# A change to a kernel

A Trainium2 kernel in raw Bass. Each change is traced through the code before it is run; then its result is given, and at the end why.

## The inputs

The reference program's inputs, by name, type and shape:

~~~text
L0_attn_x: float32 [1, 2048, 512]
L0_attn_W_DQ: float32 [128, 512]
L0_attn_W_UQ: float32 [2048, 128]
L0_attn_W_QR: float32 [1024, 128]
L0_attn_W_DKV: float32 [128, 512]
L0_attn_W_UK: float32 [2048, 128]
L0_attn_W_UV: float32 [2048, 128]
L0_attn_W_KR: float32 [64, 512]
L0_attn_W_O: float32 [512, 2048]
L0_ffn_weight: float32 [512, 512]
L0_ffn_lora_A: float32 [8, 16, 512]
L0_ffn_lora_B: float32 [8, 512, 16]
L0_ffn_router_w: float32 [8, 512]
~~~

## The kernel

This version passes the check below. Parts that the changes do not touch are left out, as marked.

~~~python
from contextlib import ExitStack
import concourse.bass as bass
from concourse import mybir
from concourse.alu_op_type import AluOpType as ALU
ACT = mybir.ActivationFunctionType
AX = mybir.AxisListType
F32 = mybir.dt.float32
F32R = mybir.dt.float32r
P = 128
SEQ = 2048
DIM = 512
KC = DIM // P
TILES = SEQ // P
HEADS = 16
LAT = 128
ROT = 64
HALF = ROT // 2
EXPERTS, RANK = 8, 16
ER = EXPERTS * RANK
# ... lines 20 to 26 left out
GROUPS = TILES // GROUP
GT = GROUP * P
# ... lines 29 to 37 left out
COUPLES = TILES // 2
CT = 2 * P
UNITS = 2 * COUPLES
UHEADS = HEADS // 2
HQ = UHEADS * CT
HW = HQ // 2
HH = UHEADS // 2
SK = 4 * P
SV = 2 * P
# ... lines 47 to 52 left out
EDGE = 56
def homes(nc, ctx, side, words, sets):
    made = []
    for tensors in sets:
        with ExitStack() as lent:
            made.append([lent.enter_context(nc.sbuf_tensor(name, [P, width], dt, side=side)) for name, width, dt in tensors])
    ctx.enter_context(nc.sbuf_tensor("home_of_" + sets[0][0][0], [P, words], F32, side=side))
    return made
class Persistent:
    def __init__(self, nc, ctx):
        def sb(name, shape, dt):
            return ctx.enter_context(nc.sbuf_tensor(name, shape, dt))
        self.ones = sb("ones", [P, 32], F32)
        ((self.cos, self.sin, self.qr_h, self.qr_l), (self.wo_first,),
         (self.rows_h, self.rows_l, self.scale, self.x_in)) = homes(nc, ctx, "left", 2 * (SEQ + CT) + 4 * GT, (
            (("cos", SEQ + CT, F32), ("sin", SEQ + CT, F32), ("qr_h", 2 * GT, F32R), ("qr_l", 2 * GT, F32R)),
            (("wo_first", WO_FIRST * DIM, F32),),
            (("rows_h0", HQ, F32R), ("rows_l0", HQ, F32R), ("scale0", HQ, F32), ("x_in0", DIM, F32))))
        ((self.absorb_h, self.absorb_l, self.cq_h, self.cq_l),
         (self.merged_h, self.x_in1)) = homes(nc, ctx, "left", 2 * HQ + 2 * (SEQ + CT), (
# ... lines 73 to 75 left out
        ((self.x_all, self.w_stage),
         (key0, key1, key2, value0, value1, self.q_h, self.q_l, self.rot_hh, self.rot_l0, prob0, prob1),
         (result0, result1, _, self.merged_l)) = homes(nc, ctx, "left", TILES * DIM + KC * C_ALL + 32, (
            (("x_all", TILES * DIM, F32), ("w_stage", KC * C_ALL, F32)),
            (*((f"key_slot{n}", SK, F32R) for n in range(3)), *((f"value_slot{n}", SV, F32R) for n in range(2)),
             ("q_h0", HQ, F32R), ("q_l0", HQ, F32R), ("rot_hh0", HQ, F32R), ("rot_l00", HQ, F32R),
             *((f"prob{n}", HW, F32) for n in range(2))),
            (("result0", DIM, F32), ("result1", DIM, F32), ("between", 3 * SK + 2 * SV - 2 * DIM, F32),
             ("merged_l", HEADS * DIM, F32R))))
        self.key_slot, self.value_slot = [key0, key1, key2], [value0, value1]
        self.prob, self.result = [prob0, prob1], [result0, result1]
        def sem(name):
            return ctx.enter_context(nc.semaphore(name))
        self.keys_in, self.values_in = sem("keys_in"), sem("values_in")
        self.q_scored, self.q_high, self.q_split = sem("q_scored"), sem("q_high"), sem("q_split")
        self.first_scattered, self.zeroed = sem("first_scattered"), sem("zeroed")
        self.turned_stored, self.y_out = sem("turned_stored"), sem("y_out")
Y_STORES = GROUPS
SPREADS = 4
def one_of(ap, n):
    return ap[bass.ds(n, 1), :, :].rearrange("a p n -> (a p) n")
def chunks(ap):
    return ap.rearrange("r (h c n) -> r h c n", h=2, c=2)
def clear_low(pool, nc, rot_l0, signal):
    for c in range(2):
        rest = slice((1 - c) * ROT, (2 - c) * ROT)
        nc.gpsimd.memset(chunks(raw(rot_l0[rest, :]))[:, :, c, :], 0.0).then_inc(signal, 1)
def gather(eng, turned, n, rot_hh, rot_l0, signal):
    mine = turned[bass.ds(n, 1), :, :, :]
    for rows in (0, ROT):
        eng.dma_start(raw(rot_hh[rows:rows + ROT, :]).rearrange("r (q n) -> r q n", q=4),
                      mine[:, 0, :, :].rearrange("a (q f) (e n) -> (f e) (a q) n", q=4, e=2)).then_inc(signal, 16)
    for c in range(2):
        eng.dma_start(chunks(raw(rot_l0[c * ROT:(c + 1) * ROT, :]))[:, :, c, :],
                      mine[:, 1, :, :].rearrange("a (h c f) (e n) -> c (f e) (a h) n", h=2, c=2, e=2)[c]).then_inc(signal, 16)
class Top:
    def __init__(self, nc, ctx):
        ctx.enter_context(nc.sbuf_tensor("edge", [P, EDGE], F32, side="right"))
        self.head_rows = ctx.enter_context(nc.sbuf_tensor("head_rows", [P, HQ], F32, side="right"))
        self.sums = ctx.enter_context(nc.sbuf_tensor("sums", [P, 512], F32, side="right"))
        ((self.q_h, self.q_l, self.rot_hh, self.rot_l0),
         (self.rows_h, self.rows_l, self.lin_in, self.gate, self.late_sums)) = homes(nc, ctx, "right", 4 * HQ, (
# ... lines 118 to 124 stand in the diff
            return ctx.enter_context(nc.sbuf_tensor(name, shape, dt))
# ... lines 126 to 132 stand in the diff
        rt = [sb("rt0", [P, GROUP, EXPERTS])]
        w_l = sb("w_l", [P, KC, C_ALL], F32R)
        rt.append(sb("rt1", [P, GROUP, EXPERTS]))
        xn = sb("xn", [P, GROUP, DIM])
        weighted = sb("weighted", [P, GROUP, ER])
        rot_a = sb("rot_a", [P, GT])
        rot_b = sb("rot_b", [P, GT])
        ident = sb("ident", [P, P])
        xt_h = sb("xt_h", [P, KC, GT + CHUNK_STEP], F32R)
        rt.append(sb("rt2", [P, GROUP, EXPERTS]))
        xt_l = sb("xt_l", [P, KC, GT + CHUNK_STEP], F32R)
        qr_stage = sb("qr_stage", [P, 2 * GT])
        b_stage = sb("b_stage", [P, DIM])
        b_h = sb("b_h", [P, DIM], F32R)
# ... lines 147 to 178 left out
        first_stats, first_var, first_dev, first_rstd = (sem(f"first_{n}") for n in ("stats", "var", "dev", "rstd"))
# ... lines 180 to 182 left out
        absorbed = sem("absorbed")
        absorb_high = sem("absorb_high")
        absorb_split = sem("absorb_split")
        w_high, w_low = sem("w_high"), sem("w_low")
        rest_high, rest_low = sem("rest_high"), sem("rest_low")
        stats_done, var_done = sem("stats_done"), sem("var_done")
        dev_done, rstd_done = sem("dev_done"), sem("rstd_done")
        norm_done = sem("norm_done")
        lora_turned = sem("lora_turned")
        lora_high = sem("lora_high")
        lora_low = sem("lora_low")
        turned = sem("turned")
        turn_high = sem("turn_high")
        turn_used = sem("turn_used")
        worked = sem("worked")
        work_high = sem("work_high")
        work_used = sem("work_used")
        based = sem("based")
        router_x = sem("router_x")
        router_e = sem("router_e")
        router_s = sem("router_s")
        shares_done = sem("shares_done")
        weighted_done = sem("weighted_done")
        linear_done = sem("linear_done")
        y_done = sem("y_done")
        rope_s = sem("rope_s")
        r_scored = sem("r_scored")
        r_read = sem("r_read")
        r_added = sem("r_added")
        r_high, r_low = sem("r_high"), sem("r_low")
        keys_out, values_out = sem("keys_out"), sem("values_out")
        keys_in, values_in = keep.keys_in, keep.values_in
        q_scored, q_high, q_split = keep.q_scored, keep.q_high, keep.q_split
        turned_stored, y_out = keep.turned_stored, keep.y_out
        uq = x_all[:, 2 * GROUP:3 * GROUP, :].rearrange("p a n -> p (a n)")
        uk = x_all[:, 3 * GROUP:4 * GROUP, :].rearrange("p a n -> p (a n)")
        NARROW, WIDE = slice(DIM, C_ALL), slice(0, DIM)
        WORK = GROUP + 3
        ROUTER = 15
# ... lines 222 to 228 stand in the diff
                sp.dma_start(x_all[:, g * GROUP:(g + 1) * GROUP, :],
                             x[g * GT:(g + 1) * GT, :].rearrange("(a p) n -> p a n", p=P)).then_inc(signal, 16)
            def load_first(a):
                sp.dma_start(x_all[:, a, :], x[a * P:(a + 1) * P, :]).then_inc(x_first[a], 16)
            for a in range(2):
                load_first(a)
            for c in range(KC):
                sp.dma_start(w_stage[:, c, NARROW], w_all[c * P:(c + 1) * P, NARROW]).then_inc(w_in[c], 16)
            for a in range(2, GROUP):
                load_first(a)
            for c in range(KC):
                sp.dma_start(w_stage[:, c, WIDE], w_all[c * P:(c + 1) * P, WIDE]).then_inc(w_wide_in[c], 16)
            sp.dma_start(uq, w_uq).then_inc(uqk_in, 16)
            sp.dma_start(uk, w_uk).then_inc(uqk_in, 16)
            load_x(1, x_next)
            sp.dma_start(b_stage[:, :], lora_b).then_inc(rest_in, 16)
            sp.dma_start(keep.cos[:, 0:SEQ], cos).then_inc(rest_in, 16)
            sp.dma_start(keep.sin[:, 0:SEQ], sin).then_inc(rest_in, 16)
            sp.dma_start(qr_stage[:, :], w_qr).then_inc(qr_in, 16)
# ... lines 248 to 251 left out
            def store_values(g):
                sp.wait_ge(work_used, WORK * g + GROUP)
                sp.dma_start(values[bass.ds(g * GROUP, GROUP), :, :].rearrange("a p n -> p a n"),
                             raw(value_out[:, :, :])).then_inc(values_out, 16)
            def store_keys(g):
                sp.wait_ge(rope_s, ROPE * (g + 1))
                out = keys[bass.ds(g * GROUP, GROUP), :, :]
                sp.dma_start(out[:, :, 0:2 * P].rearrange("a p n -> p a n"),
                             raw(key_out[:, :, 0:2 * P])).then_inc(keys_out, 16)
                for n in range(4):
                    for block in (2, 3):
                        to = (n // 2) ^ (block - 2)
                        rows = out[:, to * ROT:(to + 1) * ROT, block * P:(block + 1) * P].rearrange("a (f e) n -> e f a n", e=2)
                        sp.dma_start(rows[n % 2], raw(key_out[n * HALF:(n + 1) * HALF, :, 2 * P:3 * P])).then_inc(keys_out, 16)
            def store_turned(n):
                sp.wait_ge(r_low, n + 1)
                sp.dma_start(turned_out[n].rearrange("w p n -> p w n"),
                             raw(rot_hl[n]).rearrange("p w e n -> p w (e n)")).then_inc(turned_stored, 16)
            with sp.Fori(0, GROUPS - 1) as g:
                store_values(g)
                store_keys(g)
                sp.wait_ge(y_done, GROUP * (g + 1))
                sp.dma_start(linear[bass.ds(g * GROUP, GROUP), :, :].rearrange("a p n -> p a n"),
                             y[:, :, :]).then_inc(y_out, 16)
            sp.wait_ge(values_out, 16 * (GROUPS - 1))
            sp.wait_ge(keys_out, 16 * KEY_STORES * (GROUPS - 1))
            store_values(GROUPS - 1)
            store_turned(0)
            sp.wait_ge(turned_stored, 16)
            for t in range(2):
                since(sp, keys_in, 16 * t)
                sp.dma_start(raw(keep.key_slot[t][:, :]), one_of(keys, t)).then_inc(keys_in, 16)
                since(sp, values_in, 16 * t)
                sp.dma_start(raw(keep.value_slot[t][:, :]), one_of(values, t)).then_inc(values_in, 16)
            store_keys(GROUPS - 1)
            store_turned(1)
            sp.wait_ge(keys_out, 16 * KEY_STORES * GROUPS)
            sp.wait_ge(values_out, 16 * GROUPS)
        @block.gpsimd
        def _(pool):
# ... lines 292 to 296 left out
            for t in (keep.cos, keep.sin, raw(keep.cq_h[:, :]), raw(keep.cq_l[:, :])):
# ... lines 298 to 302 left out
            pool.wait_ge(r_low, 1)
            clear_low(pool, nc, keep.rot_l0, keep.zeroed)
            pool.wait_ge(turned_stored, 16)
            gather(pool, turned_out, 0, keep.rot_hh, keep.rot_l0, keep.first_scattered)
        CONSTANTS = EXPERTS + 4 + 2
        @block.tensor
        def _(pe):
# ... lines 310 to 320 left out
            def turn_x(a, n):
# ... lines 322 to 325 left out
                mm.then_inc(turned, 1)
# ... lines 327 to 342 left out
            def group(g, first=False, last=False):
                for a in range(GROUP):
# ... lines 345 to 357 left out
                    if last and a == 1:
                        pe.wait_ge(y_done, GROUP * g)
# ... lines 360 to 381 left out
                since(pe, y_done, GROUP * g)
# ... lines 383 to 399 left out
                mm.then_inc(based, 1)
# ... lines 401 to 406 left out
                for a in range(GROUP):
                    pe.matmul(base_ps[:, a, :], turn_h[:, a, :], b_h[:, :], start=False, stop=False)
                    pe.matmul(base_ps[:, a, :], turn_l[:, a, :], b_h[:, :], start=False, stop=False)
                    pe.matmul(base_ps[:, a, :], turn_h[:, a, :], b_l[:, :], start=False,
                              stop=True).then_inc(linear_done, 1)
# ... lines 412 to 415 left out
            with pe.Fori(1, GROUPS - 1) as g:
                group(g)
            group(GROUPS - 1, last=True)
        @block.scalar
        def _(act):
# ... lines 421 to 440 left out
            def turn_x(a, n):
                act.wait_ge(turned, n + a + 1)
# ... lines 443 to 454 left out
            def high_queries(n):
                act.wait_ge(r_added, 2 * n + 2)
                nc.scalar.copy(rot_hl[n][:, 0, :, :], rot_f[n]).then_inc(r_high, 1)
            def group(g, first=False, last=False):
                since(act, values_out, 16 * g)
# ... lines 460 to 473 left out
                since(act, keys_out, 16 * KEY_STORES * g)
# ... lines 475 to 497 left out
                if not last:
                    act.wait_ge(based, g + 1)
# ... lines 500 to 502 left out
                for a in range(GROUP):
                    act.wait_ge(linear_done, GROUP * g + a + 1)
                    nc.scalar.copy(y[:, a, :], base_ps[:, a, :]).then_inc(y_done, 1)
            group(0, first=True)
            with act.Fori(1, GROUPS - 1) as g:
                group(g)
            group(GROUPS - 1, last=True)
        @block.vector
        def _(dve):
# ... lines 512 to 539 left out
            def inverses(g):
# ... lines 541 to 578 left out
            def group(g, first=False, last=False):
# ... lines 580 to 652 left out
                nc.vector.tensor_tensor(rot_a[0:ROT, :], work_ps[0:ROT, 0, :], keep.cos[0:ROT, bass.ds(g * GT, GT)],
                                        ALU.mult).then_inc(rope_s, 1)
                nc.vector.tensor_tensor(rot_b[0:ROT, :], work_ps[ROT:P, 0, :], keep.sin[ROT:P, bass.ds(g * GT, GT)],
# ... lines 656 to 673 left out
                if not last:
# ... lines 675 to 677 left out
                    inverses(g + 1)
# ... lines 679 to 691 left out
            def turn_queries(n, banks):
                dve.wait_ge(r_scored, n + 1)
                cos, sin = (w[:, 0:CT].unsqueeze(1).to_broadcast([P, 2, CT]) for w in (keep.cos, keep.sin))
                even, odd = (banks[:, eo, :].rearrange("p (g t) -> p g t", g=2) for eo in range(2))
                for out, rows, angle in zip(prod[n], (even, odd, even, odd), (cos, sin, sin, cos)):
# ... lines 697 to 701 left out
            def low_queries(n):
                dve.wait_ge(r_high, n + 1)
                nc.vector.tensor_tensor(rot_hl[n][:, 1, :, :], rot_f[n], rot_hl[n][:, 0, :, :],
                                        ALU.subtract).then_inc(r_low, 1)
            group(0, first=True)
            with dve.Fori(1, GROUPS - 1) as g:
                group(g)
            group(GROUPS - 1, last=True)
    return y
FULL, CORNER, LATE = range(3)
# ... lines 712 to 726 left out
def sweep(eng, pair):
    def two(t, unit, k, prev):
        pair(t, unit, k, 0, FULL, prev)
        pair(t + 1, unit, k + 1, 1, FULL, FULL)
    def units(m, before, added, prev):
        for par in range(2):
            unit = Unit(m, par, added + par * (4 * m + 2))
            t = before + par * (2 * m + 2)
            pair(t, unit, 2 * m, 0, CORNER, prev)
            pair(t + 1, unit, 2 * m + 1, 1, LATE, CORNER)
            prev = LATE
            if not (isinstance(m, int) and m == 0):
                two(t + 2, unit, 0, LATE)
                prev = FULL
# ... lines 741 to 744 left out
                if closing:
                    two(t + 2 * m - 2, unit, 2 * m - 4, FULL)
                    two(t + 2 * m, unit, 2 * m - 2, FULL)
    units(0, 0, 0, None)
    units(1, 4, 4, LATE)
    done, adds = eng.alloc_register("pairs_done"), eng.alloc_register("adds_done")
    eng.reg_mov(done, 12)
    eng.reg_mov(adds, 16)
    with eng.Fori(2, COUPLES - 1) as m:
        units(m, eng.snap(done, min_val=12, max_val=PAIRS), eng.snap(adds, min_val=16, max_val=2 * PAIRS), FULL)
        eng.reg_add(done, done, 4 * m + 4)
        eng.reg_add(adds, adds, 8 * m + 4)
    before = PAIRS - 4 * COUPLES
# ... lines 758 to 764 stand in the diff
            return ctx.enter_context(nc.sbuf_tensor(name, shape, dt))
        def sem(name):
            return ctx.enter_context(nc.semaphore(name))
        key_slot, value_slot, prob, result = keep.key_slot, keep.value_slot, keep.prob, keep.result
        q_h, q_l, rot_hh, rot_l0 = [keep.q_h, top.q_h], [keep.q_l, top.q_l], [keep.rot_hh, top.rot_hh], [keep.rot_l0, top.rot_l0]
        prob_h = [sb(f"prob_h{n}", [P, HW], F32R) for n in range(2)]
        prob_l = [sb(f"prob_l{n}", [P, HW], F32R) for n in range(2)]
        total = [top.total, sb("total1", [P, HQ])]
        head_rows, sums = top.head_rows, top.sums
        (*prod, rot_f, rot_hl), (wo_rest, uv_flat), (rows1, scale1, lin_in0, gate0) = homes(nc, ctx, "left", 10 * 512, (
            (*((f"prod{n}", 512, F32) for n in range(4)), ("rot_f", 2 * 512, F32), ("rot_hl", 4 * 512, F32R)),
            (("wo_rest", (HEADS - WO_FIRST) * DIM, F32), ("uv", HEADS * LAT, F32)),
            (("rows1", HQ, F32), ("scale1", HQ, F32), ("lin_in0", DIM, F32), ("gate0", DIM, F32))))
# ... lines 778 to 781 left out
        score_ps = ctx.enter_context(nc.psum_tensor("score_ps", [P, 2, HW], F32))
        out_ps = ctx.enter_context(nc.psum_tensor("out_ps", [P, 4, 512], F32))
        def by_heads(ap, width):
            return ap.rearrange("p (h n) -> p h n", n=width)
        wo_parts = [by_heads(keep.wo_first[:, :], DIM), by_heads(wo_rest[:, :], DIM)]
        wo = [wo_parts[h // WO_FIRST][:, h % WO_FIRST, :] for h in range(HEADS)]
        uv = by_heads(uv_flat[:, :], LAT)
        merged_h, merged_l = by_heads(keep.merged_h[:, :], DIM), by_heads(keep.merged_l[:, :], DIM)
        rows, scale, rows_h, rows_l = ([by_heads(ap[:, :], P) for ap in pair] for pair in (
            (top.rows, rows1), (keep.scale, scale1), (keep.rows_h, top.rows_h), (keep.rows_l, top.rows_l)))
        x_in, lin_in, gate = ([ap[:, :] for ap in pair] for pair in (
            (keep.x_in, keep.x_in1), (lin_in0, top.lin_in), (gate0, top.gate)))
        late_sums = top.late_sums[0:(UNITS - EARLY) * UHEADS, :]
        merge_ps = [score_ps[:, b // 2, (b % 2) * DIM:(b % 2 + 1) * DIM] for b in range(4)]
        sum_ps = [score_ps[:, par, 0:DIM] for par in range(2)]
        zeroed, first_scattered = keep.zeroed, keep.first_scattered
        keys_in, values_in = keep.keys_in, keep.values_in
        turned_stored, y_out = keep.turned_stored, keep.y_out
        q_scored, q_high, q_split = keep.q_scored, keep.q_high, keep.q_split
        scored = sem("scored")
        exp_done = sem("exp_done")
        clipped = sem("clipped")
        high_done = sem("high_done")
        begun = sem("begun")
        summed = sem("summed")
        split = sem("split")
        weighed = sem("weighed")
        out_read = sem("out_read")
        score_straight, weigh_straight = sem("score_straight"), sem("weigh_straight")
        r_scored = sem("r_scored")
        r_read = sem("r_read")
        r_step = sem("r_step")
        passed = sem("passed")
        scattered = sem("scattered")
        summed_up = sem("summed_up")
# ... lines 817 to 824 left out
        EARLY_PARTS, WEIGHT_PARTS = 4, HEADS + 4
        merged = sem("merged")
        merge_high = sem("merge_high")
        merge_split = sem("merge_split")
        rows_in = [sem(f"rows_in{n}") for n in range(2)]
        scale_in = [sem(f"scale_in{n}") for n in range(2)]
        scale_spread = [sem(f"scale_spread{n}") for n in range(2)]
        gate_in = [sem(f"gate_in{n}") for n in range(2)]
        scaled = sem("scaled")
        rows_high = sem("rows_high")
        rows_split = sem("rows_split")
        sigmoid = sem("sigmoid")
        gated = sem("gated")
        projected = [sem(f"projected{n}") for n in range(2)]
# ... lines 839 to 845 stand in the diff
            unit, heads = bass.ds(t - par + half, 1), slice(half * UHEADS, (half + 1) * UHEADS)
            return rows[par][:, heads, :], heads_out[unit, :, :].rearrange(
                "a p (h t) -> (a p) h t", t=CT)[:, :, par * P:(par + 1) * P]
        def scale_of(t, par):
            return inverses[bass.ds(t - par, 2), :, par * P:(par + 1) * P].rearrange("u h t -> (u h) t")
        def closes(unit, kind, k, before):
            return not unit.has_next and kind == FULL and isinstance(k, int) and k == 2 * unit.couple - before
        @block.sync
        def _(sp):
            loads_before = sp.alloc_register("loads_before")
            def load_keys(place, k, slot):
                loaded = 16 * place
                if not isinstance(place, int):
                    sp.reg_mov(loads_before, loaded)
                    loaded = sp.snap(loads_before, min_val=0, max_val=16 * PAIRS)
                since(sp, keys_in, loaded)
                sp.dma_start(raw(key_slot[slot][:, :]), one_of(keys, k)).then_inc(keys_in, 16)
            def load_values(t, k, slot):
# ... lines 864 to 869 left out
                sp.dma_start(raw(value_slot[slot][:, :]), one_of(values, k)).then_inc(values_in, 16)
            def pair(t, unit, k, slot, kind, prev):
# ... lines 872 to 886 left out
                if kind == CORNER:
                    if prev == FULL and isinstance(t, int):
# ... lines 889 to 892 left out
                    if prev == FULL:
# ... lines 894 to 904 left out
                    home, source = rows_of(t, par, half)
                    sp.dma_start(home, source).then_inc(rows_in[par], 16)
            def load_scale(t, par):
                sp.dma_start(scale[par][0:1, :, :], scale_of(t, par).unsqueeze(0)).then_inc(scale_in[par], 16)
            def load_rest(t, par):
                since(sp, finished, t - 1)
                sp.dma_start(x_in[par], one_of(x_tiles, t)).then_inc(gate_in[par], 16)
                sp.dma_start(lin_in[par], one_of(linear, t)).then_inc(gate_in[par], 16)
            def store(t, par):
                sp.wait_ge(finished, t + 1)
                sp.dma_start(one_of(out_tiles, t), result[par][:, :]).then_inc(stored[par], 16)
            def tile(t, par):
                load_rows(t + 2, par)
                load_scale(t + 2, par)
                load_rest(t + 2, par)
                store(t, par)
            sp.wait_ge(y_out, 16 * (GROUPS - 1))
            sp.dma_start(linear[(GROUPS - 1) * GROUP:GROUPS * GROUP, :, :].rearrange("a p n -> p a n"),
                         last_rows[:, :, :]).then_inc(y_out, 16)
            sweep(sp, pair)
            load_values(PAIRS - 1, 2 * (COUPLES - 1) - 1, 1)
            sp.wait_ge(heads_stored, 16 * (UNITS - 2))
            sp.wait_ge(inverses_out, 16)
            load_rows(2, 0)
            load_scale(2, 0)
            sp.wait_ge(scored, 2 * PAIRS)
            sp.wait_ge(y_out, 16 * Y_STORES)
            load_rest(0, 0)
            load_rest(1, 1)
            load_rows(3, 1)
            load_scale(3, 1)
            sp.wait_ge(out_read, 2 * UNITS)
            sp.dma_start(one_of(heads_out, UNITS - 1), head_rows[:, :]).then_inc(last_stored, 16)
            sp.wait_ge(sums_read, UNITS)
            sp.dma_start(sums_out[UNITS - 1].rearrange("(q g) t -> q (g t)", g=2), sums[0:P:32, :]).then_inc(last_stored, 16)
# ... lines 940 to 942 left out
            sp.dma_start(late_sums, sums_out[EARLY:UNITS].rearrange("u h t -> (u h) t")).then_inc(late_in, 16)
            for par in range(2):
                load_rest(2 + par, par)
                store(par, par)
            sp.wait_ge(inverted, 2)
            sp.dma_start(inverses[EARLY:UNITS].rearrange("u h t -> (u h) t"), late_sums).then_inc(late_out, 16)
            with sp.Fori(1, COUPLES - 2) as n:
                for par in range(2):
                    tile(2 * n + par, par)
            sp.wait_ge(late_out, 16)
            for par in range(2):
                tile(TILES - 4 + par, par)
            for par in range(2):
                store(TILES - 2 + par, par)
            for par in range(2):
                sp.wait_ge(stored[par], 16 * COUPLES)
        @block.gpsimd
        def _(pool):
            clear_low(pool, nc, rot_l0[1], zeroed)
            def store(n):
                pool.wait_ge(out_read, 2 * n + 2)
                pool.dma_start(one_of(heads_out, n), head_rows[:, :]).then_inc(heads_stored, 16)
                pool.wait_ge(sums_read, n + 1)
                pool.dma_start(one_of(sums_out, n).rearrange("(q g) t -> q (g t)", g=2),
                               sums[0:P:32, :]).then_inc(sums_stored, 16)
            queries = pool.alloc_register("queries")
            pool.reg_mov(queries, 7)
            def during(n, par, first=False, has_next=True, has_second=True):
                if has_next:
                    if first:
                        pool.wait_ge(turned_stored, 32)
                    since(pool, passed, 16 * n)
                    if isinstance(n, int) and n < 2:
                        since(pool, scored, 4 * n)
                    else:
                        pool.wait_ge(q_scored, queries)
                        pool.reg_add(queries, queries, 2)
                    gather(pool, turned, n + 1, rot_hh[1 - par], rot_l0[1 - par], scattered)
                if not first:
                    store(n - 1)
                if has_second:
                    pool.wait_ge(r_step, 4 * n + 4)
                    pool.dma_start(turned[bass.ds(n + 2, 1), :, :, :].rearrange("a w p n -> p (a w) n"),
                                   raw(rot_hl[:, :, :, :]).rearrange("p w e n -> p w (e n)")).then_inc(passed, 16)
            during(0, 0, first=True)
            during(1, 1)
            with pool.Fori(1, COUPLES - 1) as m:
# ... lines 990 to 992 left out
            weights = [(wo[h], w_o[:, h, :]) for h in range(HEADS)]
            for n in range(4):
                columns = slice(n * 512, (n + 1) * 512)
                weights.append((uv_flat[:, columns], w_uv[:, columns]))
# ... lines 997 to 1001 left out
            pool.dma_start(early_sums[:, :], sums_out[0:EARLY].rearrange("u h t -> (u h) t")).then_inc(early_in, 16)
            during(UNITS - 1, 1, has_next=False, has_second=False)
            pool.wait_ge(inverted, 1)
            pool.dma_start(inverses[0:EARLY].rearrange("u h t -> (u h) t"), early_sums[:, :]).then_inc(inverses_out, 16)
# ... lines 1006 to 1031 left out
        @block.tensor
        def _(pe):
# ... lines 1034 to 1114 left out
            def weigh(t, half, slot, kind, last, turned_before=None):
# ... lines 1116 to 1118 left out
                for c in range(2):
                    if turned_before is not None:
# ... lines 1121 to 1134 left out
            def pair(t, unit, k, slot, kind, prev):
# ... lines 1136 to 1141 left out
                if kind == FULL:
                    full = unit.added + 2 * k + 2
                    for half in range(2):
                        since(pe, exp_done, 2 * t - 1 + half)
                        for crossed in (False, True):
                            half_scores(full, half, par, keys_of, crossed)
                            half_weigh(full, t - 1, half, 1 - slot, prev, crossed)
                    return
                if kind == CORNER:
                    pe.wait_ge(q_split, 2 * n + 2)
                    pe.wait_ge(first_scattered, 16 * SPREADS)
                    if isinstance(unit.couple, int) and unit.couple == 0:
                        pe.wait_ge(zeroed, 2 * par + 2)
                    since(pe, scattered, 16 * SPREADS * n)
                if kind == LATE and unit.has_next:
                    pe.wait_ge(q_split, 2 * n + 3)
                if kind == LATE and not unit.has_next:
                    pe.wait_ge(merge_split, HEADS - 2)
                since(pe, exp_done, 2 * t - 1)
                scores(0, par, keys_of, kind)
                if prev in (LATE, FULL):
                    pe.wait_ge(values_in, 16 * t)
                    weigh(t - 1, 0, 1 - slot, prev, kind == CORNER)
                if kind == LATE and unit.has_next:
                    pe.wait_ge(q_split, 2 * n + 4)
                if kind == LATE and not unit.has_next:
                    pe.wait_ge(merge_split, HEADS)
                since(pe, exp_done, 2 * t)
                scores(1, par, keys_of, kind)
                if prev is not None:
                    if prev == CORNER:
                        since(pe, out_read, 2 * n)
                    weigh(t - 1, 1, 1 - slot, prev, kind == CORNER, n if prev == CORNER and unit.has_second else None)
                if kind == CORNER:
                    if prev is not None:
                        pe.wait_ge(summed, unit.added)
                        pe.wait_ge(out_read, 2 * n - 1)
                        sum_up(1 - par, out_ps[:, 0, :])
                    if unit.has_next:
                        for half in range(2):
                            pe.wait_ge(exp_done, 2 * t + 1 + half)
                            latent(unit.next_couple, 1 - par, half)
                    else:
                        pe.wait_ge(weights_in, 16 * WEIGHT_PARTS)
                        for h in range(HEADS):
# ... lines 1187 to 1219 left out
        @block.scalar
        def _(act):
# ... lines 1222 to 1229 left out
            def read_sums(n, bank):
                act.wait_ge(summed_up, n + 1)
                since(act, sums_stored, 16 * n)
                nc.scalar.copy(sums[:, :], bank[:, 0:512]).then_inc(sums_read, 1)
            def pair(t, unit, k, slot, kind, prev):
                n, par = unit.n, unit.par
                width = HW // 2 if kind == LATE else HW
                def exponential(half):
                    act.wait_ge(scored, 2 * t + half + 1)
                    since(act, split, 2 * t + half - 1)
                    if kind == LATE:
                        act.wait_ge(begun, 2 * n + half + 1)
                    if kind == FULL:
                        act.wait_ge(summed, unit.added + 2 * k + half + 1)
                    if kind == CORNER and prev is not None:
                        act.wait_ge(summed, unit.added + half - 1)
                    nc.scalar.activation(prob[half][:, 0:width], score_ps[:, half, 0:width], ACT.Exp,
                                         scale=QK_SCALE).then_inc(exp_done, 1)
                def high(half):
                    act.wait_ge(clipped, 2 * t + half + 1)
                    since(act, weighed, 2 * t + half - 1)
                    nc.scalar.copy(prob_h[half][:, 0:width], prob[half][:, 0:width]).then_inc(high_done, 1)
                def begin(half):
                    since(act, summed_up, n - 1)
                    act.wait_ge(clipped, 2 * t + half + 1)
                    nc.scalar.copy(total[par][:, half * HW:(half + 1) * HW], prob[half][:, :]).then_inc(begun, 1)
                if kind != CORNER:
                    for half in range(2):
                        exponential(half)
                        high(half)
                    if closes(unit, kind, k, 3):
                        high_half(0, 0, 0)
# ... lines 1262 to 1266 left out
                        since(act, passed, 16 * n)
                        act.wait_ge(r_step, 4 * n + 2)
                        nc.scalar.copy(rot_hl[:, 0, :, :], rot_f[:, :, :]).then_inc(r_step, 1)
                    return
                exponential(0)
                if prev is not None:
                    act.wait_ge(weighed, 2 * t - 1)
                    read_out(n - 1, 0)
                high(0)
                exponential(1)
                begin(0)
                high(1)
                if prev is not None:
                    read_sums(n - 1, out_ps[:, 0, :])
                    act.wait_ge(weighed, 2 * t)
                    read_out(n - 1, 1)
                if unit.has_next:
                    latent_high(n + 1, 1 - par, 0)
                    latent_high(n + 1, 1 - par, 1)
                else:
                    for h in range(HEADS):
                        act.wait_ge(merged, h + 1)
                        nc.scalar.copy(merged_h[:, h, :], merge_ps[h % 4]).then_inc(merge_high, 1)
                begin(1)
            def high_half(t, par, half):
                heads = slice(half * UHEADS, (half + 1) * UHEADS)
                act.wait_ge(scaled, 2 * t + half + 1)
                nc.scalar.copy(rows_h[par][:, heads, :], rows[par][:, heads, :]).then_inc(rows_high, 1)
            def high_rows(t, par, n):
                since(act, projected[par], n)
                for half in range(2):
                    high_half(t, par, half)
            def gates(par, n):
# ... lines 1300 to 1318 left out
        @block.vector
        def _(dve):
# ... lines 1321 to 1325 left out
            def turn(n, couple):
                dve.wait_ge(r_scored, n + 1)
                tokens = bass.ds(couple * CT, CT)
                cos, sin = (w[:, tokens].unsqueeze(1).to_broadcast([P, 2, CT]) for w in (keep.cos, keep.sin))
                even, odd = (out_ps[:, 2 + eo, :].rearrange("p (g t) -> p g t", g=2) for eo in range(2))
                for out, rows, angle in zip(prod, (even, even, odd, odd), (cos, sin, sin, cos)):
# ... lines 1332 to 1355 left out
            def add(t, par, half, kind):
                sums = total[par][:, half * HW:(half + 1) * HW].rearrange("p (h t) -> p h t", t=CT)
                sums = sums[:, :, P if kind == LATE else 0:CT]
                dve.wait_ge(clipped, 2 * t + half + 1)
                nc.vector.tensor_tensor(sums, sums, by_head(half, kind), ALU.add).then_inc(summed, 1)
# ... lines 1361 to 1373 left out
            def pair(t, unit, k, slot, kind, prev):
                n, par = unit.n, unit.par
                clip(t, n, 0, kind)
                if prev == LATE:
                    dve.wait_ge(begun, 2 * n if kind == CORNER else 2 * n + 2)
                if prev == FULL:
                    dve.wait_ge(summed, unit.added - 2 if kind == CORNER else unit.added + 2 * k)
                if prev == FULL or prev == LATE and kind != CORNER:
                    add(t - 1, 1 - par if kind == CORNER else par, 1, prev)
# ... lines 1383 to 1387 left out
                    dve.wait_ge(summed, unit.added + 2 * k + 1)
                if kind != CORNER:
                    add(t, par, 0, kind)
                low(t, 1, kind)
                if kind == LATE and not has_full(unit):
                    dve.wait_ge(begun, 2 * n + 2)
                    add(t, par, 1, kind)
                if closes(unit, kind, k, 4):
                    dve.wait_ge(early_rows, 16 * 2 * EARLY_PARTS)
                    scale_half(0, 0)
                if closes(unit, kind, k, 3):
                    scale_half(0, 1)
                if closes(unit, kind, k, 2):
                    split_half(0, 0, 0)
                if closes(unit, kind, k, 1):
                    split_half(0, 0, 1)
                if kind == CORNER:
                    if unit.has_next:
                        latent_low(n + 1, 1 - par, 0)
                        latent_low(n + 1, 1 - par, 1)
                    else:
                        dve.wait_ge(early_in, 16)
                        nc.vector.reciprocal(early_sums[:, :], early_sums[:, :]).then_inc(inverted, 1)
                        for h in range(HEADS):
                            dve.wait_ge(merge_high, h + 1)
                            nc.vector.tensor_tensor(merged_l[:, h, :], merge_ps[h % 4], merged_h[:, h, :],
                                                    ALU.subtract).then_inc(merge_split, 1)
                    if unit.has_second:
                        turn(n, unit.couple + 1)
                if unit.has_second:
                    if kind == LATE and isinstance(unit.couple, int) and unit.couple == 0:
                        if par == 0:
                            dve.wait_ge(turned_stored, 32)
                            dve.wait_ge(y_out, 16 * Y_STORES)
                        add_turned(n)
                        split_turned(n)
                    if kind == FULL and prev == LATE:
# ... lines 1425 to 1463 left out
            with dve.Fori(1, COUPLES - 1) as n:
                couple(n)
            scale_rows(TILES - 1, 1, COUPLES - 1)
            gates(TILES - 1, 1)
            finish(TILES - 2, 0, COUPLES - 1)
            finish(TILES - 1, 1, COUPLES - 1)
def program(nc, x, w_all, w_uq, w_uk, w_qr, lora_b, w_uv, w_o, cos, sin, out):
    keys = nc.dram_tensor("keys", [TILES, P, SK], F32, kind="Internal").ap()
    values = nc.dram_tensor("values", [TILES, P, SV], F32, kind="Internal").ap()
    linear = nc.dram_tensor("linear", [TILES, P, DIM], F32, kind="Internal").ap()
    heads_rows = nc.dram_tensor("heads_rows", [UNITS, P, HQ], F32, kind="Internal").ap()
    sums = nc.dram_tensor("sums_rows", [UNITS, UHEADS, CT], F32, kind="Internal").ap()
    inverses = nc.dram_tensor("inverses", [UNITS, UHEADS, CT], F32, kind="Internal").ap()
    turned = nc.dram_tensor("turned", [UNITS, 2, P, 1024], F32, kind="Internal").ap()
# ... lines 1478 to 1486 stand in the diff
    x = L0_attn_x.reshape(SEQ, DIM)
    kr_even, kr_odd = L0_attn_W_KR[0::2], L0_attn_W_KR[1::2]
    w_all = np.concatenate([L0_ffn_weight, L0_ffn_lora_A.reshape(ER, DIM), L0_ffn_router_w, L0_attn_W_DKV,
                            L0_attn_W_DQ, kr_even, kr_odd, kr_odd, kr_even], axis=0).T
    def by_head(w):
        return w.reshape(HEADS, P, LAT).transpose(1, 0, 2).reshape(P, HEADS * LAT)
    w_qr = L0_attn_W_QR.reshape(2, 4, 2, HALF, 2, LAT).transpose(5, 0, 4, 2, 1, 3).reshape(LAT, 2 * GT)
    inv_freq = np.float32(10000.0) ** (-np.arange(0, ROT, 2, dtype=np.float32) / np.float32(ROT))
    angle = np.tile(inv_freq[:, None] * np.arange(SEQ, dtype=np.float32)[None, :], (P // HALF, 1))
    arrays = {
        "x": x, "w_all": w_all, "w_uq": by_head(L0_attn_W_UQ), "w_uk": by_head(L0_attn_W_UK), "w_qr": w_qr,
        "lora_b": L0_ffn_lora_B.transpose(0, 2, 1).reshape(ER, DIM),
        "w_uv": by_head(L0_attn_W_UV), "w_o": L0_attn_W_O.T.reshape(HEADS, P, DIM).transpose(1, 0, 2),
        "cos": np.cos(angle), "sin": np.sin(angle),
# ... lines 1501 to 1513 left out
~~~

## The check

Each version is built for the chip and then run in the instruction-level simulator with its race detector on. The run must end, and the outputs must be finite and agree with the reference within bounds. A version can fail by a data race, a semaphore race, a deadlock, NaN or inf, wrong values, a read of memory that it has not written, or a refusal by the build. The simulator fills memory that was never written with NaN and refuses most reads of bytes that still belong to an earlier tile.

## Change 1, to the kernel above

~~~diff
--- before.py
+++ after.py
@@ -118,7 +118,7 @@
             (("q_h1", HQ, F32R), ("q_l1", HQ, F32R), ("rot_hh1", HQ, F32R), ("rot_l01", HQ, F32R)),
             (("rows_h1", HQ, F32R), ("rows_l1", HQ, F32R), ("lin_in1", DIM, F32), ("gate1", DIM, F32), ("late_sums", CT, F32))))
         (self.total,), (self.rows,) = homes(nc, ctx, "right", HQ, ((("total0", HQ, F32),), (("rows0", HQ, F32),)))
-def prepare(nc, keep, x, w_all, w_uq, w_uk, w_qr, lora_b, cos, sin, keys, values, linear, turned_out):
+def prepare(nc, block, whole, keep, x, w_all, w_uq, w_uk, w_qr, lora_b, cos, sin, keys, values, linear, turned_out):
     ctx = ExitStack()
     with ctx:
         def sb(name, shape, dt=F32):
@@ -126,7 +126,7 @@
         def ps(name, shape):
             return ctx.enter_context(nc.psum_tensor(name, shape, F32))
         def sem(name):
-            return ctx.enter_context(nc.semaphore(name))
+            return whole.enter_context(nc.semaphore("first_" + name))
         x_all = keep.x_all[:, :].rearrange("p (t n) -> p t n", n=DIM)
         w_stage = keep.w_stage[:, :].rearrange("p (c n) -> p c n", n=C_ALL)
         w_h = sb("w_h", [P, KC, C_ALL], F32R)
@@ -222,7 +222,6 @@
         ROPE = 5
         KEY_STORES = 9
         COUNTED = 8
-        block = ctx.enter_context(nc.Block())
         @block.sync
         def _(sp):
             def load_x(g, signal):
@@ -758,7 +757,7 @@
     units(COUPLES - 1, before, 2 * before - 2 * (UNITS - 2), FULL)
 PAIRS = 2 * COUPLES * (COUPLES + 1)
 EARLY = UNITS - 2
-def attend_and_combine(nc, keep, top, keys, values, turned, w_uv, w_o, heads_out, sums_out, inverses, x, linear, last_rows, out):
+def attend_and_combine(nc, block, keep, top, keys, values, turned, w_uv, w_o, heads_out, sums_out, inverses, x, linear, last_rows, out):
     ctx = ExitStack()
     with ctx:
         def sb(name, shape, dt=F32):
@@ -839,7 +838,6 @@
         times = [sem(f"times{n}") for n in range(2)]
         finished = sem("finished")
         stored = [sem(f"stored{n}") for n in range(2)]
-        block = ctx.enter_context(nc.Block())
         x_tiles = x.rearrange("(t p) n -> t p n", p=P)
         out_tiles = out.rearrange("(t p) n -> t p n", p=P)
         def rows_of(t, par, half):
@@ -1478,9 +1476,10 @@
     with ExitStack() as ctx:
         with ExitStack() as first_phases:
             keep = Persistent(nc, first_phases)
-            last_rows = prepare(nc, keep, x, w_all, w_uq, w_uk, w_qr, lora_b, cos, sin, keys, values, linear, turned)
+            block = ctx.enter_context(nc.Block())
+            last_rows = prepare(nc, block, ctx, keep, x, w_all, w_uq, w_uk, w_qr, lora_b, cos, sin, keys, values, linear, turned)
             top = Top(nc, ctx)
-            attend_and_combine(nc, keep, top, keys, values, turned, w_uv, w_o, heads_rows, sums, inverses, x, linear, last_rows, out)
+            attend_and_combine(nc, block, keep, top, keys, values, turned, w_uv, w_o, heads_rows, sums, inverses, x, linear, last_rows, out)
 def layout(L0_attn_x, L0_attn_W_DQ, L0_attn_W_UQ, L0_attn_W_QR, L0_attn_W_DKV, L0_attn_W_UK, L0_attn_W_UV,
            L0_attn_W_KR, L0_attn_W_O, L0_ffn_weight, L0_ffn_lora_A, L0_ffn_lora_B, L0_ffn_router_w):
     import numpy as np
~~~

### Trace

1. The diff, hunk by hunk.
 - `prepare` takes two new arguments, `block` and `whole`.
 - `sem` in `prepare` allocates from `whole`, under the name `"first_" + name`. Every phase-1 semaphore now lives until the outer `ctx` closes.
 - `block = ctx.enter_context(nc.Block())` is removed from `prepare`.
 - `attend_and_combine` takes `block`.
 - Its own `nc.Block()` is removed.
 - `program` enters one `nc.Block()` on `ctx`, before `prepare`, and passes it to both phases. `Top(nc, ctx)` is still made between them. No wait, buffer, shape or index is altered.

2. Arguments. The call `prepare(nc, block, ctx, keep, x, ...)` matches `(nc, block, whole, keep, x, ...)`. The call `attend_and_combine(nc, block, keep, top, ...)` matches its signature. Closed.

3. Semaphore names and values. Do phase-1 names collide with others? `keep` owns `first_scattered`; a collision needs `sem("scattered")` in `prepare`, and no printed line there has it. Both phases use `r_scored` and `r_read`; the prefix separates them. Does a released semaphore return with an old value while phase 1 still increments it? No: `whole` keeps the phase-1 ones allocated throughout. The printed names of the two phases amount to about eighty, and some lists are left out; nothing printed points to exhaustion. Closed on what is printed.

4. What the removed block end did. Before, every engine's phase-1 section ended inside one block and the phase-2 sections began in another, so an all-engine boundary lay between them. In the new version each engine runs from its phase-1 section straight into its phase-2 section. The engines are independent instruction streams, ordered only by semaphores, as the Trainium skill's architecture page states. Every phase-2 access that conflicts with another engine's phase-1 access therefore needs a wait that covers it, its own or an earlier one. How the builder treats two `@block.sync` sections in one block is not visible, and the verdict does not rest on it.

5. Sizes. `uq` is `x_all[:, 2 * GROUP:3 * GROUP, :]` flattened, and it is filled from `by_head(W_UQ)` of HEADS * LAT = 2048 columns. So GROUP * 512 = 2048, GROUP = 4, GROUPS = 16 / 4 = 4, GT = 512.

6. The `y` buffer, first trips. `prepare` ends with `return y`, and `program` binds it to `last_rows`. ACT writes it in each group: `act.wait_ge(linear_done, GROUP * g + a + 1)`, then `nc.scalar.copy(y[:, a, :], base_ps[:, a, :]).then_inc(y_done, 1)`. SP stores it in `sp.Fori(0, GROUPS - 1)`, so g = 0, 1, 2. For g = 0 SP waits `y_done` >= 4, for g = 1 it waits 8, for g = 2 it waits 12. The three stores bring `y_out` to 48. The last group, g = 3, raises `y_done` from 12 to 16, and no phase-1 store reads it.

7. The last store is in phase 2: `sp.wait_ge(y_out, 16 * (GROUPS - 1))`, then `sp.dma_start(linear[(GROUPS - 1) * GROUP:GROUPS * GROUP, ...], last_rows[:, :, :])`. That wait is for `y_out` >= 48, which the stores of groups 0 to 2 satisfy. It says nothing about `y_done` 13 to 16. Does something earlier on SP imply 16?

8. SP's phase-1 tail, line by line.
 - `sp.wait_ge(values_out, 48)` and `sp.wait_ge(keys_out, 16 * 9 * 3 = 432)` cover earlier groups.
 - `store_values(3)` waits `work_used`, on the value path.
 - `store_turned(0)` waits `r_low` >= 1.
 - `turned_stored` >= 16 is the completion of that store.
 - `store_keys(3)` waits `rope_s` >= 20; the printed increments come from DVE's rotary work on `work_ps`.
 - `store_turned(1)` waits `r_low` >= 2.
 - The final `keys_out` and `values_out` waits are DMA completions.
 None names `y_done`.

9. Could `r_low` >= 2 carry the order? `low_queries` on DVE waits `r_high` >= n + 1. `high_queries` on ACT raises `r_high`. It is defined just before `group`, and after `group` the section prints only three calls of `group`, with no further body, so `high_queries` is called inside `group`. The last statement of `group` is the `for a in range(GROUP)` loop over the `y` copies. Hence ACT's program order is `high_queries(1)` first and the four `y` copies after. `r_high` = 2 can be visible, DVE can finish `r_low` = 2, and SP can issue `store_turned(1)` with `y[:, 0..3, :]` of group 3 still unwritten. An order the other way would need DVE to wait for `y_done` 16, directly or through another engine, before its last printed-signal increment; most of DVE's lines 656 to 691 are left out, and no printed line shows such a wait.

10. PE does not help SP either: `pe.wait_ge(y_done, GROUP * g)` with g = 3 asks for 12 only, and `since(pe, y_done, GROUP * g)` carries the same value. Both guard the previous group's bank reads.

11. Consequence. SP's DMA reads the 4 x 512 words per partition of `y` while ACT's four copies write those bytes, with no printed semaphore path from the copies to the DMA. Formerly the block boundary supplied it. This is an unordered write and read of the same SBUF bytes. If the DMA did run early, `linear` tiles 12 to 15 would also hold group 2's rows, but the race detector would meet the unordered pair itself first.

12. PSUM. HQ = 8 * 256 = 2048 and HW = 1024, so `score_ps` is 2 * 1024 fp32, which is 4 banks, and `out_ps` is 4 * 512 fp32, another 4. Together they take all 8 banks, and so overlap `base_ps` whichever banks it has. Does PE wait for ACT's last `base_ps` reads? At t = 0 the CORNER branch waits `q_split` >= 2, `first_scattered` >= 64 and `zeroed` >= 2; `since(pe, exp_done, -1)` and `since(pe, scattered, 0)` ask for nothing new. `first_scattered` follows `turned_stored` >= 16, that is `r_low` 1, before the `y` copies. The phase-1 lines that raise `q_split` are left out. The visible waits do not show that the four `y` copies have finished, so a second unordered pair, `base_ps` read against a matmul write, is possible. The Trainium skill's PSUM page warns that a bank x quadrant touched by two engines needs semaphore guarding, so this would be a fault of the same class.

13. SBUF reuse. Phase-2 tensors, for example `prob_h0`, are allocated after the phase-1 stack has released `w_h`, `xt_h` and others, and so take the same region. `clear_low(pool, nc, rot_l0[1], zeroed)` is Pool's first phase-2 instruction and carries no wait. Pool's preceding printed waits are `r_low` >= 1 and `turned_stored` >= 16. Whether `rot_l01` on the right side overlaps a live phase-1 tensor needs sizes that are left out. This stays open, and would again be the same class.

14. Deadlock. Only a boundary was removed; no wait was added and no increment dropped. Each engine's stream keeps its order, so nothing printed closes a cycle. Closed.

15. Weighing. The semaphore lifetimes were handled, but the memory orders that the boundary gave were not replaced. The surest fault is the DMA of `last_rows` guarded by `y_out` >= 48 alone against ACT's group-3 `y` copies. The `base_ps` banks and the reused SBUF rank after it. A refusal over the shared block is possible but no printed line supports it. The forecast is a data race around the phase boundary.

Verdict before the run: it fails with a data race (chance of passing: 9 in 100).

### Result

The version read memory that it had not written, or went out of bounds.

~~~text
RuntimeError: Attempt to read data for sbuf tensor xt_l (id: 54) accessed memory that's potentially conflicting with
  - rot_l01 (line 58, 
~~~

## Why change 1 failed

Another version passed the same check. Against the failing version (the hunks that bear on the fault; 4 others are left out):

~~~diff
--- before.py
+++ after.py
@@ -90,7 +90,10 @@
         self.q_scored, self.q_high, self.q_split = sem("q_scored"), sem("q_high"), sem("q_split")
         self.first_scattered, self.zeroed = sem("first_scattered"), sem("zeroed")
         self.turned_stored, self.y_out = sem("turned_stored"), sem("y_out")
+        self.keys_out, self.values_out = sem("keys_out"), sem("values_out")
+        self.based, self.linear_done, self.y_done, self.r_low = sem("based"), sem("linear_done"), sem("y_done"), sem("r_low")
 Y_STORES = GROUPS
+KEY_STORES = 9
 SPREADS = 4
 def one_of(ap, n):
     return ap[bass.ds(n, 1), :, :].rearrange("a p n -> (a p) n")
@@ -197,20 +200,18 @@
         worked = sem("worked")
         work_high = sem("work_high")
         work_used = sem("work_used")
-        based = sem("based")
+        based, linear_done, y_done = keep.based, keep.linear_done, keep.y_done
         router_x = sem("router_x")
         router_e = sem("router_e")
         router_s = sem("router_s")
         shares_done = sem("shares_done")
         weighted_done = sem("weighted_done")
-        linear_done = sem("linear_done")
-        y_done = sem("y_done")
         rope_s = sem("rope_s")
         r_scored = sem("r_scored")
         r_read = sem("r_read")
         r_added = sem("r_added")
-        r_high, r_low = sem("r_high"), sem("r_low")
-        keys_out, values_out = sem("keys_out"), sem("values_out")
+        r_high, r_low = sem("r_high"), keep.r_low
+        keys_out, values_out = keep.keys_out, keep.values_out
         keys_in, values_in = keep.keys_in, keep.values_in
         q_scored, q_high, q_split = keep.q_scored, keep.q_high, keep.q_split
         turned_stored, y_out = keep.turned_stored, keep.y_out
@@ -796,6 +796,8 @@
         zeroed, first_scattered = keep.zeroed, keep.first_scattered
         keys_in, values_in = keep.keys_in, keep.values_in
         turned_stored, y_out = keep.turned_stored, keep.y_out
+        all_keys_out, all_values_out = keep.keys_out, keep.values_out
+        based, linear_done, y_done, first_turned = keep.based, keep.linear_done, keep.y_done, keep.r_low
         q_scored, q_high, q_split = keep.q_scored, keep.q_high, keep.q_split
         scored = sem("scored")
         exp_done = sem("exp_done")
@@ -917,6 +919,7 @@
                 load_rest(t + 2, par)
                 store(t, par)
             sp.wait_ge(y_out, 16 * (GROUPS - 1))
+            sp.wait_ge(y_done, TILES)
             sp.dma_start(linear[(GROUPS - 1) * GROUP:GROUPS * GROUP, :, :].rearrange("a p n -> p a n"),
                          last_rows[:, :, :]).then_inc(y_out, 16)
             sweep(sp, pair)
@@ -956,6 +959,7 @@
                 sp.wait_ge(stored[par], 16 * COUPLES)
         @block.gpsimd
         def _(pool):
+            pool.wait_ge(based, GROUPS)
             clear_low(pool, nc, rot_l0[1], zeroed)
             def store(n):
                 pool.wait_ge(out_read, 2 * n + 2)
@@ -969,6 +973,7 @@
                 if has_next:
                     if first:
                         pool.wait_ge(turned_stored, 32)
+                        pool.wait_ge(linear_done, TILES)
                     since(pool, passed, 16 * n)
                     if isinstance(n, int) and n < 2:
                         since(pool, scored, 4 * n)
@@ -1156,6 +1161,8 @@
                 if kind == LATE and not unit.has_next:
                     pe.wait_ge(merge_split, HEADS - 2)
                 since(pe, exp_done, 2 * t - 1)
+                if prev is None:
+                    pe.wait_ge(y_done, TILES - 2)
                 scores(0, par, keys_of, kind)
                 if prev in (LATE, FULL):
                     pe.wait_ge(values_in, 16 * t)
@@ -1165,6 +1172,8 @@
                 if kind == LATE and not unit.has_next:
                     pe.wait_ge(merge_split, HEADS)
                 since(pe, exp_done, 2 * t)
+                if prev is None:
+                    pe.wait_ge(y_done, TILES)
                 scores(1, par, keys_of, kind)
                 if prev is not None:
                     if prev == CORNER:
~~~

The message names a read of `xt_l` whose bytes now belong to `rot_l01`. `xt_l` is a phase-1 tensor, and `rot_l01` is its phase-2 successor on the right side. Pool's first phase-2 work is `clear_low(pool, nc, rot_l0[1], zeroed)`, which has no wait. Pool's printed waits before it are `r_low` >= 1 and `turned_stored` >= 16, and `gather` only issues DMAs. SP's `store_turned(0)` precedes `store_keys(GROUPS - 1)`, so Pool can pass while group 3 is unfinished. The memset writes `rot_l01`, then a phase-1 instruction (likely a PE matmul) reads `xt_l`. In the original kernel, phase 2 had its own `nc.Block()`, and that boundary held Pool back.

The repair keeps `based` in `keep` and adds `pool.wait_ge(based, GROUPS)`. PE raises `based` in each group, so the memset now follows group 3's increment. `wait_ge(linear_done, TILES)` guards the first `gather` into the same home. This is a real ordering, not a silenced check.

The rule that refused the read comes from the message and the check's description. A chip would be harmed too: the Trainium skill's architecture page says that engines run independently and that unsynced access to the same memory is a real hazard. PE could read zeros as operands.

The trace in hindsight. Step 13 reached the place and left it: "Whether `rot_l01` on the right side overlaps a live phase-1 tensor needs sizes that are left out." Most are printed. `w_all` gives `C_ALL` = 512 + 128 + 8 + 128 + 128 + 4 * 32 = 1032. The left stack then puts `xt_l` at about word 42112 + 4 * `CHUNK_STEP`. Counting down from 208 KiB (53248 words), `rot_l01` covers about 42440 to 44488. They overlap for any `CHUNK_STEP` below about 590, if homes pack in order without padding. With an unguarded memset, that deserved first rank.

Step 13 also called any such fault "the same class". Here the check counted the read of bytes that another tensor had taken as a bad memory read, not as a data race. Step 15 then ranked the reused SBUF below the `y` pair and forecast a data race. That order had no support, since Pool's wait-free memset can come earlier than SP's DMA of `last_rows`.

The `y` and `base_ps` suspicions were reasonable; no run shows them failing. The passing version guards them with `sp.wait_ge(y_done, TILES)` and PE's waits for `TILES - 2` and `TILES`.

To carry over. When a block boundary between two phases that reuse SBUF is removed, take each engine's first write of the second phase, add up which first-phase tensor lies under it, and find the wait that follows that tensor's last reader. Rank a write with no wait above one with a wait that is too weak, and where a first-phase read of that tensor can still follow the write, expect the tile-ownership refusal or a data race for it.
